# A change to a kernel

A Trainium2 kernel in raw Bass. Each change is traced through the code before it is run; then its result is given, and at the end why.

## The inputs

From the reference program:

~~~python
kernel_name = 'mk_cond_seq_d2_seqx_r4_d7c5d6'
~~~

The reference program's inputs, by name, type and shape:

~~~text
x: float32 [64, 64, 512]
itok_B_17_1546: int32 [64]
itok_B_1_2: int32 [64]
_lenS: int32 [64]
L0_cond_Wq: float32 [512, 512]
L0_cond_Wk: float32 [512, 512]
L0_cond_Wv: float32 [512, 512]
L0_cond_Wp: float32 [512, 512]
L0_cond_bp: float32 [512]
L0_cond_cW1: float32 [512, 2048]
L0_cond_cb1: float32 [2048]
L0_cond_cW2: float32 [2048, 512]
L0_cond_cb2: float32 [512]
L0_cond_mW1: float32 [1024, 2048]
L0_cond_mb1: float32 [2048]
L0_cond_mW2: float32 [2048, 512]
L0_cond_mb2: float32 [512]
L1_cond_W_down: float32 [3, 512, 256]
L1_cond_b_down: float32 [3, 256]
L1_cond_W_up: float32 [3, 256, 512]
L1_cond_b_up: float32 [3, 512]
L1_cond_gamma: float32 [3, 512]
L1_cond_beta: float32 [3, 512]
~~~

## The kernel

This version passes the check below. Parts that the changes do not touch are left out, as marked.

~~~python
from contextlib import ExitStack
import concourse.bass as bass
from concourse import mybir
P = 128
F32 = mybir.dt.float32
F32R = mybir.dt.float32r
I32 = mybir.dt.int32
ALU = mybir.AluOpType
ACT = mybir.ActivationFunctionType
AX_X = mybir.AxisListType.X
B, S, D = 64, 64, 512
H = 4 * D
R, KD = 3, 256
TOK = 512
NT = B * S // TOK
BT = TOK // S
DC = D // P
JH = H // P
NP = TOK // P
SCALE = float(D) ** -0.5
LN_EPS = 1e-5
W1_STAGE, W1_RING, W2_RING = 4, 8, 2
W1_AHEAD = 4
QT, QA, QC, QM = DC, DC, JH, 2 * JH
Q_PRE = QT + QA + QC
Q_ITER = QT + QM + QA + QC
G_PRE = DC + DC + JH
G_ITER = DC + JH + DC + JH
LATE = B - BT
NG = 2 * R
NPAIR = B // 2 + 2 * ((R - 1) // 2)
NSLOT = 2 * NPAIR
UNROLL = 4
LOOPS = (NPAIR - 3) // UNROLL
CB1, MB1, BP, CB2, MB2 = 0, JH, 2 * JH, 2 * JH + DC, 2 * JH + 2 * DC
NBIAS = 2 * JH + 3 * DC
def program(nc, xT, xk, w1c, w1m, w2c, w2m, wqT, wkT, wvT, wp, bias, target, role,
            wd, wu, bd, bu, gamma, beta, out):
    wa_dram = nc.dram_tensor("wa_blocks", (2 * DC, P, D), F32).ap()
    z_dram = nc.dram_tensor("z_by_batch", (B, P, DC * S), F32).ap()
    ctx = ExitStack()
    with ctx:
        def sb(name, shape, dt=F32, on=ctx):
            return on.enter_context(nc.sbuf_tensor(name, shape, dt))
        def sem(name):
            return ctx.enter_context(nc.semaphore(name))
        def f32(ap):
            return ap.bitcast(F32)
        def hl(name, shape, on=ctx):
            return sb(name + "_hi", shape, F32R, on), sb(name + "_lo", shape, F32R, on)
        bias_sb = sb("bias_sb", [P, NBIAS])
        ident = sb("ident", [P, P])
        ident_r = sb("ident_r", [P, P], F32R)
        iota_p = sb("iota_p", [P, DC])
        iota_f = sb("iota_f", [P, NSLOT])
        ohb = sb("ohb", [P, DC, B])
        first_t = sb("first_t", [1, NPAIR], I32)
        second_t = sb("second_t", [1, NPAIR], I32)
        role_t = sb("role_t", [1, NPAIR], I32)
        brow = sb("brow", [2, R, KD + D], F32R)
        mhalf = sb("mhalf", [P, 1])
        ones2f = sb("ones2f", [2, P])
        ones2 = sb("ones2", [2, P], F32R)
        early = ExitStack()
        x_st = sb("x_st", [P, DC, TOK], on=early)
        x_hl = sb("x_hi_lo", [P, 2, DC, TOK], F32R, early)
        x_hi, x_lo = x_hl[:, 0], x_hl[:, 1]
        xk_st = sb("xk_st", [P, 2, D], on=early)
        xk_hi, xk_lo = hl("xk", [P, D], early)
        t_hi, t_lo = hl("t", [P, DC, TOK], early)
        y_hi, y_lo = hl("y", [P, DC, TOK], early)
        with ExitStack() as tile0:
            role_i = sb("role_i", [B, 1], I32, tile0)
            role_f = sb("role_f", [B, 1], on=tile0)
            batch_f = sb("batch_f", [B, 3], on=tile0)
            group_f = sb("group_f", [B, 1], on=tile0)
            onehot = sb("onehot", [B, NG], on=tile0)
            before = sb("before", [B, B], on=tile0)
            ones = sb("ones", [B, B], on=tile0)
            even = sb("even", [B, B // 2], on=tile0)
            flags = sb("flags", [B, B // 2], on=tile0)
            half = sb("half", [B, NG], on=tile0)
            start = sb("start", [B, NG], on=tile0)
            rank_r = sb("rank_r", [B, NG], on=tile0)
            rank = sb("rank", [B, 1], on=tile0)
            slot1 = sb("slot1", [B, NSLOT], on=tile0)
            slots = sb("slots", [1, 3, NPAIR, 2], on=tile0)
            empty = sb("empty", [1, NPAIR, 2], on=tile0)
            fill = sb("fill", [1, 3, NPAIR], on=tile0)
            pick = sb("pick", [1, 3, NPAIR], on=tile0)
            rows_f = sb("rows_f", [R, KD + D], on=tile0)
            rows_hi, rows_lo = hl("rows", [R, KD + D], tile0)
            wv_st = sb("wv_st", [P, DC, D], on=tile0)
        main = ExitStack()
        cf = sb("cf", [P, DC, TOK], on=main)
        zt = sb("zt", [P, 2, TOK], on=main)
        h_hi, h_lo = hl("h", [P, 2, TOK], main)
        w2_hi, w2_lo = hl("w2", [P, W2_RING, D], main)
        w2_st = sb("w2_st", [P, W2_RING, D], on=main)
        w1_st = sb("w1_st", [P, W1_STAGE, D], on=main)
        w1_hi, w1_lo = hl("w1", [P, W1_RING, D], main)
        a_hi, a_lo = hl("a", [P, DC, TOK], main)
        c_hi, c_lo = hl("c", [P, DC, TOK], main)
        xr = sb("xr", [P, DC, TOK], on=main)
        zb = sb("zb", [P, BT, DC, S], on=main)
        hf = sb("hf", [P, 2, TOK], on=main)
        mx = sb("mx", [P, 1], on=main)
        nmx = sb("nmx", [P, 1], on=main)
        rs = sb("rs", [P, 1], on=main)
        rinv = sb("rinv", [P, 1], on=main)
        pe_ = sb("p_exp", [P, P], on=main)
        pn = sb("p_norm", [P, P], on=main)
        s_sb = sb("s_sb", [P, S], on=main)
        y_sb = sb("y_sb", [P, DC, P], on=main)
        pt_hl = sb("pt_hi_lo", [P, 2, P], F32R, main)
        tgt_i = sb("tgt_i", [P, B], I32, main)
        tgt_f = sb("tgt_f", [P, B], on=main)
        main.close()
        early.close()
        wd_hi, wd_lo = hl("wd", [P, R, DC, KD])
        wu_hi, wu_lo = hl("wu", [P, R, KD // P, D])
        with ExitStack() as staging:
            l1_st = sb("l1_st", [P, R, DC * KD], on=staging)
        z_hi, z_lo = hl("z", [P, 4, DC, P])
        zs = sb("zs", [P, 4, 2, DC, S])
        sb("zt_place", [P, 2, TOK])
        hs = sb("hs", [P, 2, KD])
        ht_hi, ht_lo = hl("ht", [P, 2, KD])
        yg = sb("yg", [P, 2, D])
        sb("w2_end", [P, 3 * D])
        gam = sb("gam", [P, R, D])
        bet = sb("bet", [P, R, D])
        yo = sb("yo", [P, UNROLL, D])
        st6 = sb("st6", [P, 6])
        mv = sb("mv", [P, 2, 2])
        veps = sb("veps", [P, 2])
        rstd = sb("rstd", [P, 2])
        def bank(name):
            return ctx.enter_context(nc.psum_tensor(name, [P, 512], F32))
        hb = [bank("hb0"), bank("hb1")]
        acc = [bank(f"acc{c}") for c in range(DC)]
        sp_bank = bank("scores")
        y_bank = bank("yb")
        def s_parts(bank):
            return bank[:, 0:2 * P].rearrange("p (h n) -> p h n", h=2)
        def pt_part(bank):
            return bank[:, 2 * P:3 * P]
        def y_parts(bank):
            return bank[:].rearrange("p (c h n) -> p c h n", c=2, h=2)
        s_banks0 = [sp_bank, hb[1]]
        y_banks0 = [y_bank, hb[0]]
        d_ps = hb
        ht_ps = [sp_bank, y_bank]
        u_ps = acc
        w1_loaded = [sem(f"w1_loaded{k}") for k in range(W1_STAGE)]
        w2_loaded = [sem(f"w2_loaded{k}") for k in range(W2_RING)]
        w1_hi_s, w1_lo_s = sem("w1_hi_split"), sem("w1_lo_split")
        w2_hi_s, w2_lo_s = sem("w2_hi_split"), sem("w2_lo_split")
        h_mm = sem("h_mm")
        h_hi_s, h_lo_s = sem("h_hi_ready"), sem("h_lo_ready")
        acc_mm = sem("acc_mm")
        x0_loaded = sem("x_of_tile0_loaded")
        x_loaded, x_hi_s, x_lo_s = sem("x_loaded"), sem("x_hi_split"), sem("x_lo_split")
        xk_loaded = [sem("xk_loaded0"), sem("xk_loaded1")]
        xk_hi_s, xk_lo_s = sem("xk_hi_split"), sem("xk_lo_split")
        s_mm, s_sum, mx_s, nmx_s, exp_s = sem("scores_mm"), sem("scores_summed"), sem("row_max"), sem("neg_max"), sem("exp_done")
        rinv_s, pn_s = sem("row_inverse"), sem("p_normalised")
        pt_mm, pt_hi_s, pt_lo_s = sem("pt_mm"), sem("pt_hi_ready"), sem("pt_lo_ready")
        y_mm, y_sum, y_hi_s, y_lo_s = sem("y_mm"), sem("y_summed"), sem("y_hi_ready"), sem("y_lo_ready")
        cf_s, c_hi_s, c_lo_s = sem("cms_f32"), sem("cms_hi_ready"), sem("cms_lo_ready")
        xr_loaded, xr_sum = sem("xr_loaded"), sem("xr_summed")
        zt_s, z_ready, z_stored = sem("z_unclipped"), sem("z_ready"), sem("z_stored")
        const_in, const_s, pool_c = sem("constants_loaded"), sem("dve_constants"), sem("pool_constants")
        ohb_s, zero_p = sem("onehot_bias"), sem("p_exp_zeroed")
        qk_loaded = [sem(f"wq_wk_loaded{k}") for k in range(DC)]
        wv_loaded, wp_loaded = sem("wv_loaded"), sem("wp_loaded")
        qw_hi, qw_lo = sem("projection_hi"), sem("projection_lo")
        wa_mm, wa_out, wa_stored = sem("product_mm"), sem("product_out"), sem("product_stored")
        sort_in, sort_v, sort_mm, sorted_s = sem("roles_loaded"), sem("sort_vector"), sem("sort_mm"), sem("order_ready")
        l1_loaded, l1_hi, l1_lo = [sem("down_loaded"), sem("up_loaded")], sem("adapter_hi"), sem("adapter_lo")
        rows_loaded = sem("bias_rows_loaded")
        row_hi, row_lo, row_in = sem("bias_row_hi"), sem("bias_row_lo"), sem("bias_row_moved")
        gb_loaded, ones_s, mhalf_s = sem("gamma_beta_loaded"), sem("ones_ready"), sem("minus_half")
        zl = [sem(f"z_loaded{k}") for k in range(4)]
        zh_s, zl_s = sem("z_hi_split"), sem("z_lo_split")
        d_mm, gelu_s, ht_mm, ht_hi_s, ht_lo_s = sem("down_mm"), sem("gelu_done"), sem("ht_mm"), sem("ht_hi_ready"), sem("ht_lo_ready")
        u_mm, st_s, mv_s, ve_s = sem("up_mm"), sem("stats"), sem("mean_var"), sem("var_eps")
        rstd_s, yg_s, yo_s = sem("rstd"), sem("times_gamma"), sem("row_ready")
        a_stored = [sem(f"first_stored{k}") for k in range(2)]
        b_stored = [sem(f"second_stored{k}") for k in range(UNROLL)]
        zb_rows = zb[:].rearrange("p b c s -> p (b c s)").rearrange("p (k n) -> p k n", k=DC)
        def bcol(col):
            return bias_sb[:, col:col + 1]
        block = ctx.enter_context(nc.Block())
        @block.sync
        def _(sp):
            for k in range(DC):
                sp.dma_start(xr[:, k, :], wqT[:, k, :]).then_inc(qk_loaded[k], 16)
                sp.dma_start(zb_rows[:, k, :], wkT[:, k, :]).then_inc(qk_loaded[k], 16)
            sp.dma_start(x_st[:], xT[0]).then_inc(x0_loaded, 16)
            sp.dma_start(wv_st[:], wvT).then_inc(wv_loaded, 16)
            sp.dma_start(role_i[:], role).then_inc(sort_in, 16)
            sp.dma_start(bias_sb[:], bias).then_inc(const_in, 16)
            sp.dma_start(tgt_i[:], target.to_broadcast([P, B])).then_inc(const_in, 16)
            sp.wait_ge(qw_lo, 2 * DC)
            sp.dma_start(zb_rows, wp).then_inc(wp_loaded, 16)
            sp.wait_ge(row_lo, 1)
            for r in range(R):
                sp.dma_start(f32(brow[0:1, r, :]), f32(rows_hi[r:r + 1, :])).then_inc(row_in, 16)
                sp.dma_start(f32(brow[1:2, r, :]), f32(rows_lo[r:r + 1, :])).then_inc(row_in, 16)
            for k in range(2):
                sp.wait_ge(wa_out, DC * (k + 1))
                sp.dma_start(wa_dram[k * DC:(k + 1) * DC].rearrange("j p n -> p j n"), w1_st[:]).then_inc(wa_stored, 16)
            sp.wait_ge(wa_stored, 32)
            def load_w1(q, k, src, reuse=True):
                if reuse:
                    sp.wait_ge(w1_lo_s, q - (W1_STAGE - 1))
                sp.dma_start(w1_st[:, k % W1_STAGE, :], src).then_inc(w1_loaded[k % W1_STAGE], 16)
            def load_w2(n, k, src, reuse=True):
                if reuse:
                    sp.wait_ge(w2_lo_s, n - (W2_RING - 1))
                sp.dma_start(w2_st[:, k % W2_RING, :], src).then_inc(w2_loaded[k % W2_RING], 16)
            def head(q, n_end, src, w2_last, w2_next):
                for c in range(W1_AHEAD):
                    load_w1(q + c, c, src[c])
                    if w2_last is w2c:
                        load_w2(n_end - 3 + c, JH - 3 + c, w2_last[JH - 3 + c] if c < 3 else w2_next[0])
                    elif c % 2:
                        load_w2(n_end - 1 + c // 2, JH - 1 + c // 2, w2_last[JH - 1] if c == 1 else w2_next[0])
            def body_m(q, n):
                for k in range(W1_AHEAD, QM):
                    load_w1(q + k, k, w1m[k])
                    if k % 2:
                        j = (k - W1_AHEAD) // 2 + 1
                        load_w2(n + j, j, w2m[j])
            def body_c(q, n):
                for k in range(W1_AHEAD, QC):
                    load_w1(q + k, k, w1c[k])
                    load_w2(n + k - 3, k - 3, w2c[k - 3], reuse=not (isinstance(n, int) and k - 3 < W2_RING))
            for k in range(W1_AHEAD):
                load_w1(2 * DC + k, k, w1c[k])
            load_w2(0, 0, w2c[0], reuse=False)
            body_c(2 * DC, 0)
            with sp.Fori(0, NT - 1) as i:
                q = i * Q_ITER + Q_PRE
                n = i * (2 * JH) + JH
                head(q, n, wa_dram, w2c, w2m)
                for k in range(W1_AHEAD):
                    load_w1(q + QT + k, k, w1m[k])
                body_m(q + QT, n)
                head(q + QT + QM, n + JH, wa_dram[DC:2 * DC], w2m, w2c)
                for k in range(W1_AHEAD):
                    load_w1(q + QT + QM + QA + k, k, w1c[k])
                body_c(q + QT + QM + QA, n + JH)
            q, n = (NT - 1) * Q_ITER + Q_PRE, (NT - 1) * 2 * JH + JH
            head(q, n, w1m, w2c, w2m)
            body_m(q, n)
            load_w2(n + JH - 1, JH - 1, w2m[JH - 1])
            n_end = n + JH
            def load_z(n, slot):
                for k, table in enumerate((first_t, second_t)):
                    b = sp.value_load(table[0:1, bass.ds(n, 1)], min_val=0, max_val=B - 1)
                    sp.dma_start(zs[:, slot, k, :, :].rearrange("p c s -> p (c s)"),
                                 z_dram[bass.ds(b, 1)].rearrange("o p f -> (o p) f")).then_inc(zl[slot], 16)
            def rows_of(table, n):
                b = sp.value_load(table[0:1, bass.ds(n, 1)], min_val=0, max_val=B - 1)
                return out[bass.ds(b, 1)].rearrange("o s d -> (o s) d")
            def store_first(n, u):
                dst = rows_of(first_t, n)
                sp.wait_ge(yo_s, n + 1)
                sp.dma_start(dst, yo[0:S, u % UNROLL, :]).then_inc(a_stored[u % 2], 16)
            def store_second(n, u):
                dst = rows_of(second_t, n)
                sp.wait_ge(a_stored[u % 2], (n - u % 2) * 8 + 16)
                sp.dma_start(dst, yo[S:2 * S, u % UNROLL, :]).then_inc(b_stored[u % UNROLL], 16)
            sp.wait_ge(sorted_s, 3)
            sp.wait_ge(z_stored, (NT - 1) * 16)
            sp.wait_ge(xr_sum, NT * DC)
            sp.wait_ge(c_lo_s, NT * DC)
            for n in range(4):
                load_z(n, n)
            sp.wait_ge(w1_lo_s, q + QM)
            sp.wait_ge(w2_lo_s, n_end)
            sp.dma_start(gam[:], gamma.to_broadcast([P, R, D])).then_inc(gb_loaded, 16)
            sp.dma_start(bet[:], beta.to_broadcast([P, R, D])).then_inc(gb_loaded, 16)
            for n in range(2):
                sp.wait_ge(zl_s, n + 1)
                load_z(n + 4, n)
            def unit(m, u, load):
                if load:
                    sp.wait_ge(zl_s, m + 3)
                    load_z(m + 6, (u + 2) % 4)
                store_first(m, u)
                if not isinstance(m, int) or m:
                    store_second(m - 1, u + UNROLL - 1)
            sp.wait_ge(z_stored, NT * 16)
            unit(0, 0, True)
            sp_loops = (NPAIR - 7) // UNROLL
            with sp.Fori(0, sp_loops) as k:
                for u in range(UNROLL):
                    unit(k * UNROLL + (u + 1), u + 1, True)
            for m in range(sp_loops * UNROLL + 1, NPAIR):
                unit(m, m, m + 6 < NPAIR)
            store_second(NPAIR - 1, NPAIR - 1)
            for u in range(UNROLL):
                sp.wait_ge(b_stored[u], 16 * ((NPAIR - 1 - u) // UNROLL + 1))
            for u in range(2):
                sp.wait_ge(a_stored[u], 16 * ((NPAIR - 1 - u) // 2 + 1))
        @block.gpsimd
        def _(pool):
            pool.dma_start(rows_f[:, 0:KD], bd).then_inc(rows_loaded, 16)
            pool.dma_start(rows_f[:, KD:KD + D], bu).then_inc(rows_loaded, 16)
            nc.gpsimd.memset(ident[:], 0.0).then_inc(pool_c, 1)
            nc.gpsimd.memset(before[:], 1.0).then_inc(pool_c, 1)
            nc.gpsimd.memset(mhalf[:], -0.5).then_inc(mhalf_s, 1)
            pool.wait_ge(pool_c, 2)
            pool.wait_ge(mhalf_s, 1)
            nc.gpsimd.affine_select(out=ident[:], in_=ident[:], compare_op=ALU.not_equal, fill=1.0,
                                    base=0, pattern=[[-1, P]], channel_multiplier=1).then_inc(pool_c, 1)
            nc.gpsimd.affine_select(out=before[:], in_=before[:], compare_op=ALU.is_gt, fill=0.0,
                                    base=0, pattern=[[1, B]], channel_multiplier=-1).then_inc(pool_c, 1)
            nc.gpsimd.iota(iota_p[:], pattern=[[P, DC]], base=0, channel_multiplier=1,
                           allow_small_or_imprecise_dtypes=True).then_inc(pool_c, 1)
            nc.gpsimd.iota(iota_f[:], pattern=[[1, NSLOT]], base=0, channel_multiplier=0,
                           allow_small_or_imprecise_dtypes=True).then_inc(pool_c, 1)
            nc.gpsimd.iota(even[:], pattern=[[2, B // 2]], base=0, channel_multiplier=0,
                           allow_small_or_imprecise_dtypes=True).then_inc(pool_c, 1)
            def load_xk(t, p):
                pool.dma_start(xk_st[:, p % 2, :], xk[bass.ds(t * NP + p, 1)].rearrange("o p d -> (o p) d")
                               ).then_inc(xk_loaded[p % 2], 16)
            pool.wait_ge(x0_loaded, 16)
            for p in range(NP):
                if p >= 2:
                    pool.wait_ge(xk_lo_s, p - 1)
                pool.dma_start(xk_st[:, p % 2, :], xk[p]).then_inc(xk_loaded[p % 2], 16)
            pool.dma_start(xr[:], xT[0]).then_inc(xr_loaded, 16)
            pool.dma_start(x_st[:], xT[1]).then_inc(x_loaded, 16)
            with pool.Fori(0, NT - 1) as i:
                for p in range(NP):
                    pool.wait_ge(xk_lo_s, i * NP + (NP + p - 1))
                    load_xk(i + 1, p)
                pool.wait_ge(x_lo_s, i * DC + 2 * DC)
                nxt = (i + 2) % NT
                pool.dma_start(x_st[:], xT[bass.ds(nxt, 1)].rearrange("o p c n -> (o p) c n")).then_inc(x_loaded, 16)
                pool.wait_ge(z_ready, i * DC + DC)
                pool.dma_start(z_dram[bass.ds(i * BT, BT)].rearrange("b p f -> p b f"),
                               zb[:].rearrange("p b c s -> p b (c s)")).then_inc(z_stored, 16)
                pool.wait_ge(z_stored, i * 16 + 16)
                pool.dma_start(xr[:], xT[bass.ds(i + 1, 1)].rearrange("o p c n -> (o p) c n")).then_inc(xr_loaded, 16)
            pool.wait_ge(x_lo_s, (NT + 1) * DC)
            pool.dma_start(l1_st[:], wd.rearrange("p r k n -> p r (k n)")).then_inc(l1_loaded[0], 16)
            pool.wait_ge(l1_lo, R)
            pool.dma_start(l1_st[:], wu.rearrange("p r k n -> p r (k n)")).then_inc(l1_loaded[1], 16)
            pool.wait_ge(z_ready, NT * DC)
            pool.dma_start(z_dram[(NT - 1) * BT:NT * BT].rearrange("b p f -> p b f"),
                           zb[:].rearrange("p b c s -> p b (c s)")).then_inc(z_stored, 16)
            def inverse_std(n, slot):
                pool.wait_ge(ve_s, n + 1)
                nc.gpsimd.tensor_tensor(rstd[:, slot:slot + 1], veps[:, slot:slot + 1], mhalf[:],
                                        ALU.pow).then_inc(rstd_s, 1)
            with pool.Fori(0, NPAIR // 2) as k:
                for u in range(2):
                    inverse_std(k * 2 + u, u)
        @block.scalar
        def _(act):
            for k in range(DC):
                act.wait_ge(qk_loaded[k], 32)
                nc.scalar.copy(t_hi[:, k, :], xr[:, k, :]).then_inc(qw_hi, 1)
                nc.scalar.copy(y_hi[:, k, :], zb_rows[:, k, :]).then_inc(qw_hi, 1)
            def product(m):
                act.wait_ge(wa_mm, m + 1)
                if m == DC:
                    act.wait_ge(w1_lo_s, DC)
                    act.wait_ge(wa_stored, 16)
                k = m % DC
                nc.scalar.copy(w1_st[:, :, k * P:(k + 1) * P],
                               acc[k][:].rearrange("p (j n) -> p j n", j=DC)).then_inc(wa_out, 1)
            def split_w1(q, k):
                if isinstance(q, int) and q < 2 * DC:
                    act.wait_ge(wa_out, DC if q < DC else 2 * DC)
                else:
                    act.wait_ge(w1_loaded[k % W1_STAGE], (q - 2 * DC - k % W1_STAGE) * (16 // W1_STAGE) + 16)
                nc.scalar.copy(w1_hi[:, k % W1_RING, :], w1_st[:, k % W1_STAGE, :]).then_inc(w1_hi_s, 1)
            def split_w2(n, k):
                act.wait_ge(w2_loaded[k % W2_RING], (n - k % W2_RING) * (16 // W2_RING) + 16)
                act.wait_ge(acc_mm, n - 1)
                nc.scalar.copy(w2_hi[:, k % W2_RING, :], w2_st[:, k % W2_RING, :]).then_inc(w2_hi_s, 1)
            def split_x(t, c):
                if isinstance(t, int) and t == 0:
                    act.wait_ge(x0_loaded, 16)
                else:
                    act.wait_ge(x_loaded, t * 16)
                nc.scalar.copy(x_hi[:, c, :], x_st[:, c, :]).then_inc(x_hi_s, 1)
            def softmax(m):
                act.wait_ge(nmx_s, m + 1)
                for k in range(2):
                    r = slice(k * S, (k + 1) * S)
                    ins = nc.scalar.activation(pe_[r, r], s_sb[r, :], ACT.Exp, bias=nmx[r, :], scale=SCALE,
                                               accum_out=rs[r, :])
                ins.then_inc(exp_s, 1)
            def split_xk(m, p):
                act.wait_ge(xk_loaded[p % 2], (m - p % 2) * 8 + 16)
                nc.scalar.copy(xk_hi[:], xk_st[:, p % 2, :]).then_inc(xk_hi_s, 1)
            def split_pt(m, bank):
                act.wait_ge(pt_mm, m + 1)
                nc.scalar.copy(pt_hl[:, 0], pt_part(bank)).then_inc(pt_hi_s, 1)
            def split_y(m, p, h):
                act.wait_ge(y_sum, m * 2 + h + 1)
                nc.scalar.copy(y_hi[:, 2 * h:2 * h + 2, p * P:(p + 1) * P], y_sb[:, 2 * h:2 * h + 2]).then_inc(y_hi_s, 1)
            def attention(m, s):
                p = s // 4
                if s % 4 == 0:
                    softmax(m + p)
                if s % 4 == 1:
                    split_pt(m + p, sp_bank)
                    split_xk(m + p, p)
                if s % 4 == 2:
                    split_y(m + p, p, 0)
                    split_y(m + p, p, 1)
            def stage_a(g, q, pos):
                for c in range(DC):
                    act.wait_ge(h_mm, g + c + 1)
                    nc.scalar.activation(a_hi[:, c, :], hb[c % 2][:], ACT.Identity,
                                         bias=bcol(BP + c)).then_inc(h_hi_s, 1)
                    split_w1(q + c + W1_AHEAD, pos + c + W1_AHEAD)
            def gelu(g, j, col):
                act.wait_ge(h_mm, g + j + 1)
                act.wait_ge(h_lo_s, g + j - 1)
                nc.scalar.activation(h_hi[:, j % 2, :], hb[j % 2][:], ACT.Gelu, bias=bcol(col + j))
                nc.scalar.activation(hf[:, j % 2, :], hb[j % 2][:], ACT.Gelu,
                                     bias=bcol(col + j)).then_inc(h_hi_s, 1)
            def stage_c(g, q, pos, n, x_next):
                for j in range(JH):
                    split_w1(q + j + W1_AHEAD, pos + j + W1_AHEAD)
                    gelu(g, j, CB1)
                    split_w2(n + j + 1, j + 1)
                    if 4 <= j < 4 + DC:
                        split_x(x_next, j - 4)
            def stage_m(g, q, pos, n, pair, last=False):
                for j in range(JH):
                    for k in (2 * j, 2 * j + 1):
                        if not last or k + W1_AHEAD < QM:
                            split_w1(q + k + W1_AHEAD, pos + k + W1_AHEAD)
                    gelu(g, j, MB1)
                    if not last or j + 1 < JH:
                        split_w2(n + j + 1, j + 1)
                    if pair is not None:
                        attention(pair, j)
                    if last:
                        split_l1(j)
                        if j >= JH - 2:
                            split_z(j - (JH - 2), j - (JH - 2))
            def split_l1(j):
                for load, w, j0 in ((0, wd_hi, 4), (1, wu_hi, 10)):
                    if j0 <= j < j0 + R:
                        act.wait_ge(l1_loaded[load], 16)
                        nc.scalar.copy(w[:, j - j0].rearrange("p k n -> p (k n)"), l1_st[:, j - j0, :]).then_inc(l1_hi, 1)
            def split_z(n, slot):
                if isinstance(n, int) and n < 2:
                    act.wait_ge(l1_lo, 2 * R)
                act.wait_ge(zl[slot], (n - slot) * 8 + 32)
                nc.scalar.copy(z_hi[:, slot].rearrange("p c (k s) -> p c k s", k=2),
                               zs[:, slot].rearrange("p k c s -> p c k s")).then_inc(zh_s, 1)
            def cms_hi(t):
                for c in range(DC):
                    act.wait_ge(cf_s, t * DC + c + 1)
                    nc.scalar.copy(c_hi[:, c, :], cf[:, c, :]).then_inc(c_hi_s, 1)
            for c in range(DC):
                split_x(0, c)
            for m in (1, 3):
                product(m)
            for k in range(DC):
                split_w1(k, k)
            act.wait_ge(wv_loaded, 16)
            for c in range(DC):
                act.wait_ge(h_mm, c + 1)
                nc.scalar.copy(t_hi[:, c, :], hb[c % 2][:]).then_inc(h_hi_s, 1)
                if c == 0:
                    act.wait_ge(wp_loaded, 16)
                nc.scalar.copy(a_hi[:, c, :], wv_st[:, c, :]).then_inc(qw_hi, 1)
                nc.scalar.copy(c_hi[:, c, :], zb_rows[:, c, :]).then_inc(qw_hi, 1)
            act.wait_ge(zero_p, 1)
            softmax(0)
            for p in range(NP):
                split_pt(p, s_banks0[p % 2])
                split_xk(p, p)
                if p:
                    split_y(p - 1, p - 1, 0)
                    split_y(p - 1, p - 1, 1)
                if p + 1 < NP:
                    softmax(p + 1)
                product(DC + p)
            for k in range(2):
                split_w1(DC + k, DC + k)
            split_y(NP - 1, NP - 1, 0)
            split_y(NP - 1, NP - 1, 1)
            for k in range(2, DC):
                split_w1(DC + k, DC + k)
            stage_a(DC, QT, QT)
            act.wait_ge(row_in, 2 * R * 16)
            act.wait_ge(w2_loaded[0], 16)
            nc.scalar.copy(w2_hi[:, 0, :], w2_st[:, 0, :]).then_inc(w2_hi_s, 1)
            for j in range(JH):
                split_w1(QT + QA + j + W1_AHEAD, j + W1_AHEAD)
                gelu(2 * DC, j, CB1)
                if j == 0:
                    act.wait_ge(w2_loaded[1], 16)
                    nc.scalar.copy(w2_hi[:, 1, :], w2_st[:, 1, :]).then_inc(w2_hi_s, 1)
                else:
                    split_w2(j + 1, j + 1)
                if 4 <= j < 4 + DC:
                    split_x(1, j - 4)
            with act.Fori(0, NT - 1) as i:
                g = i * G_ITER + G_PRE
                q = i * Q_ITER + Q_PRE
                n = i * (2 * JH) + JH
                for c in range(DC):
                    for e in ((), (0, 1), (2,), (3,))[c]:
                        act.wait_ge(cf_s, i * DC + e + 1)
                        nc.scalar.copy(c_hi[:, e, :], cf[:, e, :]).then_inc(c_hi_s, 1)
                    act.wait_ge(h_mm, g + c + 1)
                    nc.scalar.copy(t_hi[:, c, :], hb[c % 2][:]).then_inc(h_hi_s, 1)
                    split_w1(q + c + W1_AHEAD, c + W1_AHEAD)
                stage_m(g + DC, q + QT, QT, n, i * NP + NP)
                stage_a(g + DC + JH, q + QT + QM, QT + QM)
                stage_c(g + 2 * DC + JH, q + QT + QM + QA, 0, n + JH, i + 2)
            cms_hi(NT - 1)
            g, q, n = (NT - 1) * G_ITER + G_PRE, (NT - 1) * Q_ITER + Q_PRE, (NT - 1) * 2 * JH + JH
            stage_m(g, q, 0, n, None, last=True)
            def gelu_pair(n, slot):
                act.wait_ge(d_mm, n + 1)
                nc.scalar.activation(hs[:, slot, :], d_ps[slot][:, 0:KD], ACT.Gelu).then_inc(gelu_s, 1)
            def unit(n, u, z, d, after):
                act.wait_ge(ht_mm, n + 1)
                nc.scalar.copy(ht_hi[:, u % 2, :], ht_ps[u % 2][:, 0:KD]).then_inc(ht_hi_s, 1)
                if d:
                    gelu_pair(n + 1, (u + 1) % 2)
                if z:
                    if after:
                        act.wait_ge(u_mm, n)
                    split_z(n + 3, (u + 3) % 4)
            gelu_pair(0, 0)
            split_z(2, 2)
            unit(0, 0, True, True, False)
            unit(1, 1, True, True, True)
            with act.Fori(0, LOOPS) as k:
                for u in range(UNROLL):
                    unit(k * UNROLL + (2 + u), 2 + u, True, True, True)
            for n in range(LOOPS * UNROLL + 2, NPAIR):
                unit(n, n % 4, n + 3 < NPAIR, n + 1 < NPAIR, True)
        @block.vector
        def _(dve):
            nc.vector.memset(pe_[:], 0.0).then_inc(zero_p, 1)
            nc.vector.memset(ones[:], 1.0).then_inc(const_s, 1)
            dve.wait_ge(pool_c, 7)
            nc.vector.tensor_copy(ident_r[:], ident[:]).then_inc(const_s, 1)
            def split_projection(n, lo, hi, src):
                dve.wait_ge(qw_hi, n + 1)
                nc.vector.tensor_tensor(lo, src, f32(hi), ALU.subtract).then_inc(qw_lo, 1)
            nc.vector.memset(ones2f[:], 1.0).then_inc(ones_s, 1)
            dve.wait_ge(ones_s, 1)
            nc.vector.tensor_copy(ones2[:], ones2f[:]).then_inc(ones_s, 1)
            for k in range(DC):
                split_projection(2 * k, t_lo[:, k, :], t_hi[:, k, :], xr[:, k, :])
                split_projection(2 * k + 1, y_lo[:, k, :], y_hi[:, k, :], zb_rows[:, k, :])
            def product(k):
                dve.wait_ge(wa_mm, k + 1)
                nc.vector.tensor_copy(w1_st[:, :, k * P:(k + 1) * P],
                                      acc[k][:].rearrange("p (j n) -> p j n", j=DC)).then_inc(wa_out, 1)
            def onehot_bias():
                dve.wait_ge(const_in, 32)
                nc.vector.tensor_copy(tgt_f[:], tgt_i[:]).then_inc(const_s, 1)
                dve.wait_ge(const_s, 3)
                for c in range(DC):
                    nc.vector.tensor_scalar(ohb[:, c, :], tgt_f[:], iota_p[:, c:c + 1], bcol(CB2 + c),
                                            ALU.is_equal, ALU.add).then_inc(ohb_s, 1)
            did = [0]
            def link(ins):
                did[0] += 1
                ins.then_inc(sort_v, 1)
                dve.wait_ge(sort_v, did[0])
            def sort_groups():
                dve.wait_ge(sort_in, 16)
                link(nc.vector.tensor_copy(role_f[:], role_i[:]))
                link(nc.vector.tensor_scalar(role_f[:], role_f[:], 0.0, float(R - 1), ALU.max, ALU.min))
                link(nc.vector.tensor_copy(batch_f[:, 0:1], iota_p[0:B, 0:1]))
                link(nc.vector.memset(batch_f[:, 1:2], 1.0))
                link(nc.vector.tensor_copy(batch_f[:, 2:3], role_f[:]))
                link(nc.vector.tensor_scalar(group_f[:], batch_f[:, 0:1], float(LATE), float(R), ALU.is_ge, ALU.mult))
                link(nc.vector.tensor_tensor(group_f[:], group_f[:], role_f[:], ALU.add))
                link(nc.vector.tensor_scalar(onehot[:], iota_f[0:B, 0:NG], group_f[:], None, ALU.is_equal))
# ... lines 592 to 604 left out
            def sort_pairs():
# ... lines 606 to 612 left out
                link(nc.vector.tensor_tensor(pick[:, 2], fill[:, 2], slots[:, 0, :, 1], ALU.add))
                nc.vector.tensor_copy(first_t[:], pick[:, 0]).then_inc(sorted_s, 1)
                nc.vector.tensor_copy(role_t[:], pick[:, 1]).then_inc(sorted_s, 1)
                nc.vector.tensor_copy(second_t[:], pick[:, 2]).then_inc(sorted_s, 1)
            def split_w1(q, k):
                dve.wait_ge(w1_hi_s, q + 1)
                nc.vector.tensor_tensor(w1_lo[:, k % W1_RING, :], w1_st[:, k % W1_STAGE, :],
                                        f32(w1_hi[:, k % W1_RING, :]), ALU.subtract).then_inc(w1_lo_s, 1)
            def split_w2(n, k):
                dve.wait_ge(w2_hi_s, n + 1)
                nc.vector.tensor_tensor(w2_lo[:, k % W2_RING, :], w2_st[:, k % W2_RING, :],
                                        f32(w2_hi[:, k % W2_RING, :]), ALU.subtract).then_inc(w2_lo_s, 1)
            def split_x(t, c):
                dve.wait_ge(x_hi_s, t * DC + c + 1)
                nc.vector.tensor_tensor(x_lo[:, c, :], x_st[:, c, :], f32(x_hi[:, c, :]),
                                        ALU.subtract).then_inc(x_lo_s, 1)
# ... lines 629 to 639 left out
            def normalise_p(m):
                dve.wait_ge(exp_s, m + 1)
                nc.vector.reciprocal(rinv[:], rs[:]).then_inc(rinv_s, 1)
                dve.wait_ge(rinv_s, m + 1)
                nc.vector.tensor_scalar(pn[:], pe_[:], rinv[:], None, ALU.mult).then_inc(pn_s, 1)
            def split_xk(m, p):
                dve.wait_ge(xk_hi_s, m + 1)
                nc.vector.tensor_tensor(xk_lo[:], xk_st[:, p % 2, :], f32(xk_hi[:]),
                                        ALU.subtract).then_inc(xk_lo_s, 1)
            def split_pt(m, bank):
                dve.wait_ge(pt_hi_s, m + 1)
                nc.vector.tensor_tensor(pt_hl[:, 1], pt_part(bank), f32(pt_hl[:, 0]), ALU.subtract).then_inc(pt_lo_s, 1)
            def sum_y(m, h, bank):
                dve.wait_ge(y_mm, m * 2 + h + 1)
                nc.vector.reduce_sum(y_sb[:, 2 * h:2 * h + 2], y_parts(bank).rearrange("p c h n -> p c n h"),
                                     AX_X).then_inc(y_sum, 1)
            def split_y(m, p, h):
                dve.wait_ge(y_hi_s, m * 2 + h + 1)
                half = (slice(None), slice(2 * h, 2 * h + 2), slice(p * P, (p + 1) * P))
                nc.vector.tensor_tensor(y_lo[half], y_sb[:, 2 * h:2 * h + 2], f32(y_hi[half]),
                                        ALU.subtract).then_inc(y_lo_s, 1)
            def attention(m, s):
                p = s // 4
                if s % 4 == 0:
                    row_max(m + p, sp_bank)
                    normalise_p(m + p)
                if s % 4 == 1:
                    split_pt(m + p, sp_bank)
                    split_xk(m + p, p)
                if s % 4 == 2:
                    split_y(m + p, p, 0)
                    sum_y(m + p, 1, y_bank)
                    split_y(m + p, p, 1)
            def t_lo_half(g, c):
                dve.wait_ge(h_hi_s, g + c + 1)
                nc.vector.tensor_tensor(t_lo[:, c, :], hb[c % 2][:], f32(t_hi[:, c, :]),
                                        ALU.subtract).then_inc(h_lo_s, 1)
# ... lines 677 to 687 left out
            def h_lo_half(g, j):
                dve.wait_ge(h_hi_s, g + j + 1)
                nc.vector.tensor_tensor(h_lo[:, j % 2, :], hf[:, j % 2, :], f32(h_hi[:, j % 2, :]),
                                        ALU.subtract).then_inc(h_lo_s, 1)
            def stage_c(g, q, pos, n, x_next, more={}):
                for j in range(JH):
                    split_w1(q + j + W1_AHEAD, pos + j + W1_AHEAD)
                    h_lo_half(g, j)
                    split_w2(n + j + 1, j + 1)
                    if 4 <= j < 4 + DC:
                        split_x(x_next, j - 4)
                    if j in more:
                        more[j]()
# ... lines 701 to 718 left out
            def split_l1(j):
                for w_hi, w_lo, j0, at in ((wd_hi, wd_lo, 4, 0), (wu_hi, wu_lo, 10, R)):
                    if j0 <= j < j0 + R:
                        r = j - j0
                        dve.wait_ge(l1_hi, at + r + 1)
                        nc.vector.tensor_tensor(w_lo[:, r].rearrange("p k n -> p (k n)"), l1_st[:, r, :],
                                                f32(w_hi[:, r]).rearrange("p k n -> p (k n)"),
                                                ALU.subtract).then_inc(l1_lo, 1)
            def split_z(n, slot):
                dve.wait_ge(zh_s, n + 1)
                nc.vector.tensor_tensor(z_lo[:, slot].rearrange("p c (k s) -> p c k s", k=2),
                                        zs[:, slot].rearrange("p k c s -> p c k s"),
                                        f32(z_hi[:, slot]).rearrange("p c (k s) -> p c k s", k=2),
                                        ALU.subtract).then_inc(zl_s, 1)
            def batches(ap):
                return ap.rearrange("p (b s) -> p b s", s=S)
            def cms_f32(t, c, n_end):
                if c == 0:
                    dve.wait_ge(acc_mm, n_end)
                oh = ohb[:, c, bass.ds(t * BT, BT)]
                nc.vector.tensor_tensor(batches(cf[:, c, :]), batches(acc[c][:]),
                                        oh.unsqueeze(2).to_broadcast([P, BT, S]),
                                        ALU.add).then_inc(cf_s, 1)
            def add_x(t, c):
                dve.wait_ge(cf_s, t * DC + c + 1)
                dve.wait_ge(xr_loaded, t * 16 + 16)
                nc.vector.tensor_tensor(xr[:, c, :], xr[:, c, :], cf[:, c, :], ALU.add).then_inc(xr_sum, 1)
            def cms_lo(t, c):
                dve.wait_ge(c_hi_s, t * DC + c + 1)
                nc.vector.tensor_tensor(c_lo[:, c, :], cf[:, c, :], f32(c_hi[:, c, :]),
                                        ALU.subtract).then_inc(c_lo_s, 1)
            def z_chunk(t, c, n_end):
                if c == 0:
                    dve.wait_ge(acc_mm, n_end)
                    dve.wait_ge(xr_sum, t * DC + DC)
                nc.vector.scalar_tensor_tensor(out=zt[:, c % 2, :], in0=acc[c][:], scalar=bcol(MB2 + c),
                                               in1=xr[:, c, :], op0=ALU.add, op1=ALU.add).then_inc(zt_s, 1)
                dve.wait_ge(zt_s, t * DC + c + 1)
                nc.vector.tensor_scalar(zb[:, :, c, :], batches(zt[:, c % 2, :]), 0.0, 1.0,
                                        ALU.max, ALU.min).then_inc(z_ready, 1)
# ... lines 759 to 793 left out
            dve.wait_ge(ohb_s, DC)
            with dve.Fori(0, NT - 1) as i:
                g = i * G_ITER + G_PRE
                q = i * Q_ITER + Q_PRE
# ... lines 798 to 826 left out
            def stats(n, u):
                dve.wait_ge(u_mm, n + 1)
                nc.vector.bn_stats(st6[:], u_ps[u % 4][:]).then_inc(st_s, 1)
            def moments(n, slot):
                nc.vector.bn_aggr(mv[:, slot], st6[:]).then_inc(mv_s, 1)
                dve.wait_ge(mv_s, n + 1)
                nc.vector.tensor_scalar(veps[:, slot:slot + 1], mv[:, slot, 1:2], LN_EPS, None, ALU.add).then_inc(ve_s, 1)
            def of_role(table, r):
                return table[:, bass.ds(r, 1), :].rearrange("p o d -> p (o d)")
            def centre(n, u, r):
                nc.vector.scalar_tensor_tensor(out=yg[:, u % 2, :], in0=u_ps[u % 4][:], scalar=mv[:, u % 2, 0:1],
                                               in1=of_role(gam, r), op0=ALU.subtract, op1=ALU.mult).then_inc(yg_s, 1)
            def scale_shift(n, u, r, reuse):
                if reuse:
                    dve.wait_ge(b_stored[u % 4], (n - u % 4) * (16 // UNROLL))
                dve.wait_ge(yg_s, n + 1)
                dve.wait_ge(rstd_s, n + 1)
                nc.vector.scalar_tensor_tensor(out=yo[:, u % 4, :], in0=yg[:, u % 2, :], scalar=rstd[:, u % 2:u % 2 + 1],
                                               in1=of_role(bet, r), op0=ALU.mult, op1=ALU.add).then_inc(yo_s, 1)
            def unit(n, u, z, tail, reuse):
                if tail:
                    r = dve.value_load(role_t[0:1, bass.ds(n - 1, 1)], min_val=0, max_val=R - 1)
                    stats(n - 1, u - 1)
                    dve.wait_ge(st_s, n)
# ... lines 851 to 866 left out
            for n in range(1, 5):
                unit(n, n, True, True, False)
            dve_loops = (NPAIR - 7) // UNROLL
            with dve.Fori(0, dve_loops) as k:
                for u in range(UNROLL):
                    unit(k * UNROLL + (5 + u), 5 + u, True, True, True)
            for n in range(dve_loops * UNROLL + 5, NPAIR):
                unit(n, n, n + 2 < NPAIR, True, True)
            last = NPAIR - 1
            r = dve.value_load(role_t[0:1, last:last + 1], min_val=0, max_val=R - 1)
            stats(last, last)
            dve.wait_ge(st_s, NPAIR)
            moments(last, last % 2)
            centre(last, last, r)
            scale_shift(last, last, r, True)
        @block.tensor
        def _(pe):
            def mm3(ps, w, x, first, last):
                nc.tensor.matmul(ps, w[0], x[0], start=first, stop=False)
                nc.tensor.matmul(ps, w[0], x[1], start=False, stop=False)
                return nc.tensor.matmul(ps, w[1], x[0], start=False, stop=last)
            def chunk(pair, k, cols):
                return [half[:, k, cols] for half in pair]
            ALL = slice(0, TOK)
            def w1_block(k, c):
                cols = slice(c * P, (c + 1) * P)
                return w1_hi[:, k % W1_RING, cols], w1_lo[:, k % W1_RING, cols]
            def product_rows(m, k, lhs, rhs):
                rows = slice(m * P, (m + 1) * P)
                ins = mm3(acc[m][:], chunk(lhs, k, rows), chunk(rhs, k, ALL), k == 0, k == DC - 1)
                if k == DC - 1:
                    ins.then_inc(wa_mm, 1)
            def product2(m):
                if m == 0:
                    pe.wait_ge(wa_out, DC)
                for k in range(DC):
                    if m == 0:
                        pe.wait_ge(qw_lo, 2 * DC + 2 * k + 2)
                    product_rows(m, k, (a_hi, a_lo), (c_hi, c_lo))
            def sort_counts():
                pe.wait_ge(sort_v, 8)
                nc.tensor.matmul(y_bank[0:B, 0:NG], before[:], onehot[:], start=True, stop=True).then_inc(sort_mm, 1)
                nc.tensor.matmul(y_bank[0:B, NG:2 * NG], ones[:], onehot[:], start=True, stop=True).then_inc(sort_mm, 1)
            def sort_gather():
                pe.wait_ge(sort_v, 8 + 2 * NG + 1 + (NG - 1) + 4)
                for v in range(3):
                    ins = nc.tensor.matmul(y_bank[0:1, 64 + v * NSLOT:64 + (v + 1) * NSLOT], batch_f[:, v:v + 1],
                                           slot1[:], start=True, stop=True)
                ins.then_inc(sort_mm, 1)
            def project(g, c, w, x, first=None):
                if first is not None:
                    pe.wait_ge(w1_lo_s, first)
                else:
                    pe.wait_ge(h_lo_s, g + c - 1)
                for k in range(DC):
                    ins = mm3(hb[c % 2][:], w1_block(w + c, k), chunk(x, k, ALL), k == 0, k == DC - 1)
                ins.then_inc(h_mm, 1)
            def half_step(pos, bank, kq, x, first, last, ready=None):
                for k in range(DC):
                    if ready is not None and k in (0, DC - 1):
                        pe.wait_ge(h_lo_s, ready - (k == 0))
                    ins = mm3(hb[bank][:], w1_block(pos + kq, k), chunk(x, k, ALL), first and k == 0, last and k == DC - 1)
                if last:
                    ins.then_inc(h_mm, 1)
            def second_layer(g_next, j, free=None):
                pe.wait_ge(h_lo_s, g_next)
                if free is not None:
                    pe.wait_ge(*free)
                for c in range(DC):
                    cols = slice(c * P, (c + 1) * P)
                    ins = mm3(acc[c][:], (w2_hi[:, j % W2_RING, cols], w2_lo[:, j % W2_RING, cols]),
                              (h_hi[:, j % 2, :], h_lo[:, j % 2, :]), j == 0, j == JH - 1)
                ins.then_inc(acc_mm, 1)
# ... lines 940 to 951 left out
            def turn_p(m, bank):
                pe.wait_ge(pn_s, m + 1)
                nc.tensor.transpose(pt_part(bank), pn[:], ident[:]).then_inc(pt_mm, 1)
# ... lines 955 to 968 left out
            def attention(m, s, before_second_layer):
                p = s // 4
                if before_second_layer:
                    if s % 4 == 2:
                        values(m + p, 0, y_bank)
                    return
                if s % 4 == 0:
                    scores(m + p, p, sp_bank)
# ... lines 977 to 980 left out
            def stage_c(g, free, more={}):
                for j in range(JH):
                    half_step(0, j % 2, j, (a_hi, a_lo), True, True, g if j == 0 else None)
                    if j:
                        second_layer(g + j, j - 1, free if j == 1 else None)
                    if j in more:
                        more[j]()
# ... lines 988 to 1030 left out
            stage_c(2 * DC, None, {4: sort_counts, 10: sort_gather})
            with pe.Fori(0, NT - 1) as i:
                g = i * G_ITER + G_PRE
                pe.wait_ge(x_lo_s, i * DC + 2 * DC)
# ... lines 1035 to 1052 left out
            def pair_role(n):
                return pe.value_load(role_t[0:1, bass.ds(n, 1)], min_val=0, max_val=R - 1)
            def rows(ap, r):
                return ap[:, bass.ds(r, 1)].rearrange("p o n -> p (o n)")
            def down(n, u):
                r = pair_role(n)
                pe.wait_ge(zl_s, n + 1)
                ps = d_ps[u % 2][:, 0:KD]
                nc.tensor.matmul(ps, ones2[:], rows(brow[:, :, 0:KD], r), start=True, stop=False)
                for k in range(DC):
                    w = [rows(half[:, :, k, :], r) for half in (wd_hi, wd_lo)]
                    ins = mm3(ps, (z_hi[:, u % 4, k, :], z_lo[:, u % 4, k, :]), w, False, k == DC - 1)
                ins.then_inc(d_mm, 1)
            def turn(n, u):
# ... lines 1067 to 1078 left out
                for k in range(DC):
                    for z in (z_hi, z_lo):
                        nc.tensor.matmul(ps[:, k * P:(k + 1) * P], z[:, u % 4, k, :], ident_r[:], start=False,
                                         stop=False)
                return r
            def up(n, u, r):
                pe.wait_ge(ht_lo_s, n + 1)
                for k in range(KD // P):
                    w = [rows(half[:, :, k, :], r) for half in (wu_hi, wu_lo)]
                    cols = slice(k * P, (k + 1) * P)
                    ins = mm3(u_ps[u % 4][:], (ht_hi[:, u % 2, cols], ht_lo[:, u % 2, cols]), w, False,
                              k == KD // P - 1)
                ins.then_inc(u_mm, 1)
            def unit(n, u, d):
                r = turn(n, u)
                if d:
                    down(n + 1, u + 1)
                up(n, u, r)
            down(0, 0)
            for n in range(4):
                unit(n, n, True)
            pe_loops = (NPAIR - 5) // UNROLL
            with pe.Fori(0, pe_loops) as k:
                for u in range(UNROLL):
                    unit(k * UNROLL + (4 + u), u, True)
            for n in range(pe_loops * UNROLL + 4, NPAIR):
                unit(n, n, n + 1 < NPAIR)
def kernel(**inputs):
    import numpy as np
    import concourse.bacc as bacc
    from concourse.bass_utils import run_bass_kernel_spmd
    a = {k.removeprefix("L0_cond_").removeprefix("L1_cond_"): np.asarray(v) for k, v in inputs.items()}
    def rows(w):
        return w.reshape(-1, P, w.shape[-1]).transpose(1, 0, 2)
    def blocks(w):
        k, n = w.shape
        return w.reshape(k // D, DC, P, n // P, P).transpose(3, 0, 2, 1, 4).reshape(-1, P, D)
    x = a["x"].reshape(NT, TOK, DC, P)
    arrays = {
# ... lines 1118 to 1139 left out
    args = [nc.dram_tensor(n, v.shape, mybir.dt.from_np(v.dtype), kind="ExternalInput").ap() for n, v in arrays.items()]
    out = nc.dram_tensor("out", (B, S, D), F32, kind="ExternalOutput").ap()
    program(nc, *args, out)
    r = run_bass_kernel_spmd(nc, [arrays], core_ids=[0])
    return r.results[0]["out"]
~~~

## The check

Each version is built for the chip and then run in the instruction-level simulator with its race detector on. The run must end, and the outputs must be finite and agree with the reference within bounds. A version can fail by a data race, a semaphore race, a deadlock, NaN or inf, wrong values, a read of memory that it has not written, or a refusal by the build. The simulator fills memory that was never written with NaN and refuses most reads of bytes that still belong to an earlier tile. The race detector takes semaphore waits and drains, with what follows from them, as order. Queue order serves between TensorE's matmuls and transposes, except in the row-tile case below; on another engine it does not order a compute instruction's write after an earlier compute instruction's read, whatever the distance. It also counts as data races, when nothing orders them, two engines on one PSUM bank and 32-partition quadrant, reads included; two matmuls from different row tiles of one tiling mode into one bank and quadrant; and two Pool instructions in which different Q7 cores both read or both write the same 16 partitions, the cores being counted from each operand's start partition. A wait on an engine's compute instruction covers its earlier compute instructions. Most reads of SBUF or PSUM bytes last written under another tensor's name are refused, padding included.

## Change 1, to the kernel above

~~~diff
--- before.py
+++ after.py
@@ -262,15 +262,9 @@
                     b = sp.value_load(table[0:1, bass.ds(n, 1)], min_val=0, max_val=B - 1)
                     sp.dma_start(zs[:, slot, k, :, :].rearrange("p c s -> p (c s)"),
                                  z_dram[bass.ds(b, 1)].rearrange("o p f -> (o p) f")).then_inc(zl[slot], 16)
-            def rows_of(table, n):
-                b = sp.value_load(table[0:1, bass.ds(n, 1)], min_val=0, max_val=B - 1)
-                return out[bass.ds(b, 1)].rearrange("o s d -> (o s) d")
-            def store_first(n, u):
-                dst = rows_of(first_t, n)
-                sp.wait_ge(yo_s, n + 1)
-                sp.dma_start(dst, yo[0:S, u % UNROLL, :]).then_inc(a_stored[u % 2], 16)
             def store_second(n, u):
-                dst = rows_of(second_t, n)
+                b = sp.value_load(second_t[0:1, bass.ds(n, 1)], min_val=0, max_val=B - 1)
+                dst = out[bass.ds(b, 1)].rearrange("o s d -> (o s) d")
                 sp.wait_ge(a_stored[u % 2], (n - u % 2) * 8 + 16)
                 sp.dma_start(dst, yo[S:2 * S, u % UNROLL, :]).then_inc(b_stored[u % UNROLL], 16)
             sp.wait_ge(sorted_s, 3)
@@ -290,7 +284,6 @@
                 if load:
                     sp.wait_ge(zl_s, m + 3)
                     load_z(m + 6, (u + 2) % 4)
-                store_first(m, u)
                 if not isinstance(m, int) or m:
                     store_second(m - 1, u + UNROLL - 1)
             sp.wait_ge(z_stored, NT * 16)
@@ -304,8 +297,6 @@
             store_second(NPAIR - 1, NPAIR - 1)
             for u in range(UNROLL):
                 sp.wait_ge(b_stored[u], 16 * ((NPAIR - 1 - u) // UNROLL + 1))
-            for u in range(2):
-                sp.wait_ge(a_stored[u], 16 * ((NPAIR - 1 - u) // 2 + 1))
         @block.gpsimd
         def _(pool):
             pool.dma_start(rows_f[:, 0:KD], bd).then_inc(rows_loaded, 16)
@@ -358,9 +349,23 @@
                 pool.wait_ge(ve_s, n + 1)
                 nc.gpsimd.tensor_tensor(rstd[:, slot:slot + 1], veps[:, slot:slot + 1], mhalf[:],
                                         ALU.pow).then_inc(rstd_s, 1)
-            with pool.Fori(0, NPAIR // 2) as k:
-                for u in range(2):
-                    inverse_std(k * 2 + u, u)
+            def store_first(n, u):
+                b = pool.value_load(first_t[0:1, bass.ds(n, 1)], min_val=0, max_val=B - 1)
+                dst = out[bass.ds(b, 1)].rearrange("o s d -> (o s) d")
+                pool.wait_ge(yo_s, n + 1)
+                pool.dma_start(dst, yo[0:S, u % UNROLL, :]).then_inc(a_stored[u % 2], 16)
+            inverse_std(0, 0)
+            pool_loops = (NPAIR - 2) // UNROLL
+            with pool.Fori(0, pool_loops) as k:
+                for u in range(UNROLL):
+                    store_first(k * UNROLL + u, u)
+                    inverse_std(k * UNROLL + (u + 1), (u + 1) % 2)
+            for n in range(pool_loops * UNROLL, NPAIR):
+                store_first(n, n)
+                if n + 1 < NPAIR:
+                    inverse_std(n + 1, (n + 1) % 2)
+            for u in range(2):
+                pool.wait_ge(a_stored[u], 16 * ((NPAIR - 1 - u) // 2 + 1))
         @block.scalar
         def _(act):
             for k in range(DC):
~~~

### Trace

**Step 1. The hunks in order.**
- Hunk 1 (SP helpers): `rows_of` and `store_first` go. `store_second` loads its own batch number from `second_t` and keeps its wait on `a_stored[u % 2]`.
- Hunk 2 (SP `unit`): the call `store_first(m, u)` goes, and with it SP's wait on `yo_s`.
- Hunk 3 (SP end): the final waits on the two `a_stored` semaphores go.
- Hunk 4 (Pool end): `store_first` now runs on Pool. It reads `first_t`, waits on `yo_s`, stores `yo[0:S, u % UNROLL, :]` to `out` and increments `a_stored[u % 2]`. It is interleaved with `inverse_std`; a loop of `UNROLL`, a tail and the final `a_stored` waits follow.

No allocation or shape changes.

**Step 2. Trip counts.** R = 3 and B = 64, so NPAIR = 32 + 2·1 = 34. `pool_loops = (34 - 2) // 4` = 8.
- `inverse_std(0, 0)` runs first.
- Trip k = 0 stores pairs 0, 1, 2, 3 and takes inverses 1, 2, 3, 4 in slots 1, 0, 1, 0.
- Trip k = 4 stores 16 to 19 and takes inverses 17 to 20.
- Trip k = 7 stores 28 to 31 and takes inverses 29 to 32.
- The tail n = 32 stores 32 and takes inverse 33 in slot 1; n = 33 only stores.

All 34 stores and 34 inverses are issued once. Slots match `rstd[:, u % 2:u % 2 + 1]`, since 4k is even. The yo slot is u % 4 = n % 4 everywhere, including n = 32 (slot 0) and 33 (slot 1). The index n stays at most 33 in `first_t` of 34 columns. The counts close.

**Step 3. Who wrote `first_t` before Pool reads it?** DVE writes it with `nc.vector.tensor_copy(first_t[:], pick[:, 0]).then_inc(sorted_s, 1)`. Pool has no wait on `sorted_s`. The first Pool `value_load` comes after `inverse_std(0, 0)`, whose `pool.wait_ge(ve_s, n + 1)` is met by DVE's later `veps` instruction of pair 0. A wait on an engine's compute instruction covers its earlier compute instructions, so the copy into `first_t` is ordered before the load. This closes on the `ve_s` wait.

**Step 4. Can the new Pool order deadlock?** Pool stores pair n, waiting for `yo_s` ≥ n + 1, before it takes inverse n + 1. DVE's printed tail runs `stats(last, last)`, `moments`, `centre`, `scale_shift` for pair 33 after the unit for n = 33, which starts with `stats(n - 1, u - 1)`. The middle of DVE `unit` is left out, so its exact order is not fixed here. With one pair's tail per unit, `yo` of pair n needs only `rstd_s` ≥ n + 1, which Pool has already produced. DVE also waits on `b_stored[u % 4]` for pair n − 4, which SP stores in its unit n − 3. That unit first asks `zl_s` ≥ n, already behind DVE's position if its z split runs ahead as `n + 2 < NPAIR` indicates. No cycle appears in the printed lines.

**Step 5. Operands and bytes.** Pool issues a DMA from SBUF to DRAM of one dtype, which the Trainium skill's DMA page allows on the SWDGE path. The second half of `yo` reaches SP through DVE, `yo_s`, Pool's wait, the first store, `a_stored` and SP's wait. This chain rests wholly on what SP's `a_stored` wait proves, so that wait is next.

**Step 6. What did the old order give `a_stored`?** In the old SP stream unit m ran `store_first(m)` and then `store_second(m - 1)`.
- Unit 0: first store 0, on `a_stored[0]`.
- Unit 1: first store 1, on `a_stored[1]`, then a wait for `a_stored[0]` ≥ 0·8 + 16 = 16.
- Unit 2: first store 2, on `a_stored[0]`, issued only after that wait for 16.

So first store n + 2 was always issued after SP had seen first store n complete. Each semaphore had at most one DMA in flight, and two semaphores were enough.

**Step 7. What orders first stores 0 and 2 now?** Pool's stream is store 0 (`a_stored[0]`), inverse 1, store 1 (`a_stored[1]`), inverse 2, store 2 (`a_stored[0]`). Between stores 0 and 2 the waits on Pool are `ve_s` ≥ 2, `yo_s` ≥ 2, `ve_s` ≥ 3 and `yo_s` ≥ 3. All come from DVE. Does DVE wait for store 0 on the way? `scale_shift` waits on `b_stored` only when `reuse` is set, and the printed range `for n in range(1, 5)` passes False, covering pairs 0 to 3. The `yo` slots 0, 1 and 2 are distinct, so no buffer wait is needed there. Pool waits on `a_stored` only at its very end. SP's wait for 16 sits in `store_second(0, ...)`, and nothing makes Pool or DVE follow it before pair 2.

**Step 8. Could an indirect chain through the z loads supply the order?** Pair 2's z is loaded by `for n in range(4): load_z(n, n)`, before any unit. SP's unit 1 loads pair 7, ahead of `store_second(0, ...)` in that unit. Pair 2's results therefore need nothing that follows SP's wait on first store 0. No chain.

**Step 9. A middle and a late pair.** For n = 16, first store 18 needs `yo_s` ≥ 19. `scale_shift(18)` waits for `b_stored[2]` ≥ (18 − 2)·4 = 64, which is four stores: pairs 2, 6, 10, 14. That proves first store 14 done through SP's wait, not 16. For n = 31, first store 33 rests on `b_stored` of pair 29, which again does not cover 31. The gap recurs at every pair; the `b_stored` window is four deep while the semaphores alternate by two.

**Step 10. What does the wait mean then?** First stores 0 and 2 may both be in flight on `a_stored[0]`, each contributing 16. SP's wait for 16 can be met by some increments of store 0 and some of store 2. The Trainium skill's DMA page says the 16 engines finish independently, and that two in-flight DMAs sharing a semaphore can pass an earlier wait before the earlier transfer has landed. Being issued on one queue does not order their completion. This is a wait that different increments can meet.

**Step 11. Consequences and the remaining end waits.** DVE's reuse of slot 0 for pair 4 is proved safe for `yo[0:S]` only through that same wait, so a data race could follow, but it derives from the semaphore fault. The last waits, `16 * ((NPAIR - 1 - u) // 2 + 1)` = 272 for both parities, equal 17 stores each. They count all increments and are sound.

**Step 12. Weighing.** Counts, `first_t` and operands hold, and no deadlock shows. The two-deep `a_stored` semaphores lost the SP wait that kept one store in flight on each. The first conflict is at first stores 0 and 2 against SP's wait for 16, present in the ordering whatever the timing. The forecast is a semaphore race; a data race on `yo` ranks second, as its result.

Verdict before the run: it fails with a semaphore race (chance of passing: 6 in 100).

### Result

The version failed with a semaphore race.

~~~text
SemaphoreRace: Pool (I-1489) increments semaphore 193:first_stored0 from 16 to 32 and is not ordered after SP (I-8550)'s wait for it >= 16, which can be met by Pool (I-1443) (incremented it to 16) and also by this update: on hardware the wait may pass after either.
~~~

## Trying a fix

Steps 7 and 10 found this: I-1443 and I-1489 are Pool's first stores 0 and 2 on `first_stored0`, and I-8550 is SP's wait for 16. Each semaphore needs one store in flight; four match the existing `b_stored` window without an added Pool wait.

~~~diff
--- before.py
+++ after.py
@@ -187,5 +187,5 @@
         u_mm, st_s, mv_s, ve_s = sem("up_mm"), sem("stats"), sem("mean_var"), sem("var_eps")
         rstd_s, yg_s, yo_s = sem("rstd"), sem("times_gamma"), sem("row_ready")
-        a_stored = [sem(f"first_stored{k}") for k in range(2)]
+        a_stored = [sem(f"first_stored{k}") for k in range(UNROLL)]
         b_stored = [sem(f"second_stored{k}") for k in range(UNROLL)]
         zb_rows = zb[:].rearrange("p b c s -> p (b c s)").rearrange("p (k n) -> p k n", k=DC)
@@ -266,5 +266,5 @@
                 b = sp.value_load(second_t[0:1, bass.ds(n, 1)], min_val=0, max_val=B - 1)
                 dst = out[bass.ds(b, 1)].rearrange("o s d -> (o s) d")
-                sp.wait_ge(a_stored[u % 2], (n - u % 2) * 8 + 16)
+                sp.wait_ge(a_stored[u % UNROLL], (n - u % UNROLL) * (16 // UNROLL) + 16)
                 sp.dma_start(dst, yo[S:2 * S, u % UNROLL, :]).then_inc(b_stored[u % UNROLL], 16)
             sp.wait_ge(sorted_s, 3)
@@ -354,5 +354,5 @@
                 dst = out[bass.ds(b, 1)].rearrange("o s d -> (o s) d")
                 pool.wait_ge(yo_s, n + 1)
-                pool.dma_start(dst, yo[0:S, u % UNROLL, :]).then_inc(a_stored[u % 2], 16)
+                pool.dma_start(dst, yo[0:S, u % UNROLL, :]).then_inc(a_stored[u % UNROLL], 16)
             inverse_std(0, 0)
             pool_loops = (NPAIR - 2) // UNROLL
@@ -365,6 +365,6 @@
                 if n + 1 < NPAIR:
                     inverse_std(n + 1, (n + 1) % 2)
-            for u in range(2):
-                pool.wait_ge(a_stored[u], 16 * ((NPAIR - 1 - u) // 2 + 1))
+            for u in range(UNROLL):
+                pool.wait_ge(a_stored[u], 16 * ((NPAIR - 1 - u) // UNROLL + 1))
         @block.scalar
         def _(act):
~~~

First store n + 4 needs `yo_s`, whose DVE producer waits on `b_stored` for second store n, issued after SP's wait on first store n. That orders each reuse. The final counts are 9, 9, 8 and 8 stores, 34 in all. Two more semaphores are needed; index 193 leaves room below 256. The left-out middle of DVE `unit` and duplicate batches in `out` remain small risks. A pass is likely. Chance of passing: 90 in 100.

The patched version passed the check.

The run confirms that four `a_stored` semaphores, with the wait, increment and end counts to match, leave no race in the simulator; the patched version was not run on a chip. The patch cures the fault and keeps the move to Pool, at the price of two more semaphores. Another place to mend is Pool's `store_first`: a wait there for store n - 2 would keep two semaphores but narrow the overlap of first stores; this was not run. The four edits were tested together, none alone.

## Why change 1 failed

The message names the missing order after the wait. For a `>=` wait like this one, an increment which the wait did not count is safe when it is ordered after the wait, or after the increments that the wait counted. Store 2 has neither order, since Pool does not wait for store 0 before it issues store 2. Before the change, SP's own stream gave that order, since its wait in `store_second(m - 1, ...)` stood ahead of the next `store_first` on the same semaphore.

A chip could be harmed too. By the Trainium skill's DMA page, 16 engines finish independently, so parts of both stores can make 16 before store 0 has landed. SP may then store, and pair 4 overwrite `yo` slot 0, too early; not run.

The trace in hindsight. The forecast was right. Steps 7 and 10 decided it, and both hold. Step 9 says too much where `b_stored[2]` "proves" first store 14 done: increments of first store 16 can help to meet SP's wait for 14, so that proof fails with the same fault.

The recounts agree: 34 pairs, 8 loop trips, 64 for `b_stored[2]` at pair 18, 272 at each end wait.

Steps 4 and 7 lean on DVE `unit`, partly left out; that the `False` range covers pairs 0 to 3 is inferred from `stats(n - 1, u - 1)`.

The patched version, with the same interleaving, settles the deadlock doubt of step 4 in the simulator. The `yo` reuse race that step 11 derives is absent there: the wait for pair 0 now counts only pair 0's store.

To carry over. When DMA issue moves to another queue, check whether a wait left behind on the old queue also kept two transfers off one semaphore. Where a wait counts only some of the transfers on a semaphore, compare the number of semaphores in rotation with the number of transfers that the remaining waits allow in flight.
